# A change to a kernel

A Trainium2 kernel in raw Bass. Each change is traced through the code before it is run; then its result is given, and at the end why.

## The inputs

From the reference program:

~~~python
kernel_name = 'mk_decoder_preln_d1_seqx_r4_3567b8'
~~~

The reference program's inputs, by name, type and shape:

~~~text
x: float32 [64, 256, 256]
ctx_1024: float32 [64, 120, 256]
L0_attn_W: float32 [768, 256]
L0_attn_b: float32 [768]
L0_xattn_Wq: float32 [256, 256]
L0_xattn_Wkv: float32 [32, 256]
L0_xattn_Wc: float32 [256, 256]
L0_ffn_W_router: float32 [256, 4]
L0_ffn_W1: float32 [4, 256, 1024]
L0_ffn_b1: float32 [4, 1024]
L0_ffn_Wo: float32 [1024, 256]
L0_ffn_bo: float32 [256]
L0_ffn_ln_gamma: float32 [256]
L0_ffn_ln_beta: float32 [256]
~~~

## The kernel

This version passes the check below. Parts that the changes do not touch are left out, as marked.

~~~python
from contextlib import ExitStack
import concourse.bass as bass
from concourse import mybir
from concourse.alu_op_type import AluOpType as ALU
F32 = mybir.dt.float32
F32R = mybir.dt.float32r
BF16 = mybir.dt.bfloat16
U32 = mybir.dt.uint32
I32 = mybir.dt.int32
ACT = mybir.ActivationFunctionType
AX_X = mybir.AxisListType.X
P = 128
C = 256
KC = C // P
T = 256
NT = T // P
H = 16
D = C // H
HP = H // KC
M = 120
E = 4
I = 1024
NTERM = 6
KR = NTERM * D
# ... lines 25 to 29 left out
TS = TILE // P
MI = I // P
ROW = C + 1
# ... lines 33 to 41 left out
        self.sem = sem
        self.per_sequence = per_sequence
    def value(self, b, k=None):
        return b * self.per_sequence + (self.per_sequence if k is None else k)
def begun(b):
    return not isinstance(b, int) or b >= 0
def decoder_kernel(nc, x, ctxT, wqkvT, bqkT, bv, wqT, wkvT, wcT, w_router, w1, b1T, wo, bo, gamma, beta, consts, out):
    B = x.shape[0]
    assert B % 2 == 0 and B >= 8
    with ExitStack() as stack:
        def sb(name, shape, dt=F32):
            return stack.enter_context(nc.sbuf_tensor(name, shape, dt))
        def signal(name, per_sequence, step=1):
            return Signal(stack.enter_context(nc.semaphore(name)), per_sequence * step)
        def dma_signal(name, per_sequence):
            return [Signal(stack.enter_context(nc.semaphore(f"{name}{par}")), 16 * per_sequence) for par in range(2)]
        def semaphore(name):
            return stack.enter_context(nc.semaphore(name))
        psum = stack.enter_context(nc.psum_tensor("psum", [P, 8, 512], F32))
        S_BANKS, ST_BANKS, Y_BANKS, MISC_BANKS = (0, 1), (2, 3), (4, 5), (6, 7)
        ROOM = B * T + TILE
        rows_dram = nc.dram_tensor("rows_dram", (E * ROOM + TILE, ROW), F32).ap()
# ... lines 64 to 75 left out
        ident = consts_sb[:, 0:P]
# ... lines 77 to 79 left out
        bqk_sb = sb("bqk_sb", [P, 2 * KC])
        bv_sb = sb("bv_sb", [P, C])
        wq_sb = sb("wq_sb", [P, KC, C])
        wmk_sb = sb("wmk_sb", [P, KC, KR])
        wmv_sb = sb("wmv_sb", [P, KC, D])
        wc_sb = sb("wc_sb", [P, KC, C])
# ... lines 86 to 92 left out
        padding = sb("padding", [P, TS, ROW])
# ... lines 94 to 119 left out
        KP = during_attention("KP", [P, 2, H, T], BF16)
        V = during_attention("V", [P, 2, NT, H, 2 * D])
# ... lines 122 to 124 left out
        PA = during_attention("PA", [P, H, T])
        PB = during_attention("PB", [P, H, P])
# ... lines 127 to 130 left out
        cz = during_attention("cz", [P, NT, C])
# ... lines 132 to 138 left out
        QC = during_attention("QC", [P, 2, H, T], BF16)
# ... lines 140 to 147 left out
        cv = during_attention("cv", [P, 2, D])
        VC = during_attention("VC", [P, 2, 2 * D])
# ... lines 150 to 162 left out
        x2 = during_attention("x2", [P, 2, NT, ROW])
        rz = during_attention("rz", [P, NT, C])
# ... lines 165 to 167 left out
        rrstd = during_attention("rrstd", [P, NT])
        wr_sb = during_attention("wr_sb", [P, KC, E])
        before_bf = during_attention("before_bf", [P, P], BF16)
        prefer = consts_sb[:, 3 * P + M + 3:3 * P + M + 3 + E]
        greatest = during_attention("greatest", [P, NT])
        equal = during_attention("equal", [P, NT, E])
        chosen = during_attention("chosen", [P, NT, E])
        chosen_bf = during_attention("chosen_bf", [P, NT, E], BF16)
        place = during_attention("place", [P, NT, E])
        row_no = during_attention("row_no", [P, NT])
        row_u = during_attention("row_u", [P, 2, NT], U32)
        w1_in = during_attention("w1_in", [P, 2, W1_COLS])
# ... lines 180 to 185 stand in the diff
        w1_high = sb("w1_high", [P, 2, KC, I], F32R)
        w1_low = sb("w1_low", [P, 2, KC, I], F32R)
        wo_high = sb("wo_high", [P, MI, C], F32R)
        wo_low = sb("wo_low", [P, MI, C], F32R)
        fzT_high = sb("fzT_high", [P, KC, TILE], F32R)
        fzT_low = sb("fzT_low", [P, KC, TILE], F32R)
        hT_high = sb("hT_high", [P, MI, TILE], F32R)
        hT_low = sb("hT_low", [P, MI, TILE], F32R)
        fz = sb("fz", [P, TS, C])
        zb = sb("zb", [P, 2, TS, C])
        xb = sb("xb", [P, 2, TS, C])
        ysum = sb("ysum", [P, TS, C])
        final = sb("final", [P, 2, TS, C])
        fx = sb("fx", [P, 2, TS, ROW])
# ... lines 200 to 208 left out
        plan_step = semaphore("plan_step")
        padding_made = semaphore("padding_made")
        padded = semaphore("padded")
# ... lines 212 to 230 left out
        wo_split = semaphore("wo_split")
# ... lines 232 to 236 left out
        rzT_made = signal("rzT_made", 1)
        rzT_copied = signal("rzT_copied", 1)
        logits_made = signal("logits_made", 1)
        rank_made = signal("rank_made", 1)
        ln3_step = signal("ln3_step", 3 * NT)
        ln3_rstd = signal("ln3_rstd", 2)
        route_step = signal("route_step", 6)
        number_made = signal("number_made", 1)
        place_step = signal("place_step", 5)
        consts_in = semaphore("consts_in")
        consts_ready = semaphore("consts_ready")
# ... lines 248 to 256 stand in the diff
        x_loaded = dma_signal("x_loaded", 1)
        xres_loaded = dma_signal("xres_loaded", 1)
        ctx_loaded = dma_signal("ctx_loaded", KC)
        q_packed = dma_signal("q_packed", NTERM)
        k_packed = dma_signal("k_packed", NTERM)
        mx_packed = dma_signal("mx_packed", 2)
        cq_packed = dma_signal("cq_packed", NTERM)
        cmx_packed = dma_signal("cmx_packed", 2)
        xT_made = signal("xT_made", 1)
        q_made = signal("q_made", 1)
        k_made = signal("k_made", 1)
# ... lines 268 to 325 left out
        ln1_rstd = signal("ln1_rstd", 2)
        ln2_rstd = signal("ln2_rstd", 2)
        q_low = signal("q_low", 1)
# ... lines 329 to 331 left out
        passed_sp = semaphore("passed_sp")
        passed_pool = semaphore("passed_pool")
        passed_dve = semaphore("passed_dve")
        passed_act = semaphore("passed_act")
        def steps(eng, body):
            for i in range(-1, B + LAGS):
                body(i, i % 2)
        def runs(i, lag):
            return not isinstance(i, int) or 0 <= i - lag < B
        def tile_steps(eng, body):
            for k in range(4):
                body(k, k % 2)
            end = TILES - 1 - (TILES - 1) % 2
            with eng.Fori(4, end, 2) as k:
                body(k, 0)
                body(k + 1, 1)
            for k in range(end, TILES + 2):
                body(k, k % 2)
# ... lines 350 to 376 stand in the diff
                    sp.sem_inc(passed_sp, 1)
                sp.dma_start(x_in[:, par], x[bass.ds(b % B, 1)].rearrange("o (t p) c -> p (o t) c", p=P)).then_inc(x_loaded[par].sem, 16)
            def pack(b, par, terms, part, parts, ready, packed, dst, reader):
                sp.wait_ge(ready.sem, ready.value(b))
                sp.sem_inc(passed_sp, 1)
                if part == 0 and begun(b - 2):
                    sp.wait_ge(reader.sem, reader.value(b - 2))
                    sp.sem_inc(passed_sp, 1)
                for t in range(NTERM):
                    if terms[t] == part:
                        sp.dma_start(dst[D * t:D * t + D, par].rearrange("d h n -> d (h n)"), parts[:, part, :]).then_inc(packed[par].sem, 16)
            def load_residual(b, par):
# ... lines 389 to 392 left out
            def load_ctx(b, par):
# ... lines 394 to 396 left out
                for c in range(KC):
                    sp.dma_start(ctx_sb[:, par, c, :], by_dim(ctxT[bass.ds(b, 1)].rearrange("o r m -> (o r) m"), c)).then_inc(ctx_loaded[par].sem, 16)
# ... lines 399 to 405 left out
            def send_self_max(b, par):
# ... lines 407 to 410 left out
                for part in range(2):
                    sp.dma_start(QP[KR + part:KR + part + 1, par], mxT[H * part:H * part + H, :]).then_inc(mx_packed[par].sem, 16)
            def send_cross_max(b, par):
                sp.wait_ge(cmxT_copied.sem, cmxT_copied.value(b))
                sp.sem_inc(passed_sp, 1)
                for part in range(2):
                    sp.dma_start(QC[KR + 1 + part:KR + 2 + part, par], cmxT[H * part:H * part + H, :]).then_inc(cmx_packed[par].sem, 16)
# ... lines 418 to 427 left out
            def body(i, par):
                if runs(i, 0):
                    pack(i, par, K_PARTS, 0, k_parts, k_high, k_packed, KP, st_made)
                if runs(i, 1):
                    send_self_max(i - 1, 1 - par)
                if runs(i, -2) and begun(i):
                    load_x(i + 2, par)
                if runs(i, 0):
                    pack(i, par, K_PARTS, 1, k_parts, k_mid, k_packed, KP, st_made)
                    pack(i, par, K_PARTS, 2, k_parts, k_low, k_packed, KP, st_made)
# ... lines 438 to 441 left out
                    load_ctx(i - 1, 1 - par)
                    store_w1_piece(i - 1, 1 - par)
                if runs(i, 0):
                    load_w1_piece(i, par)
                if runs(i, 2):
                    pack(i - 2, par, Q_PARTS, 0, cq_parts, cq_high, cq_packed, QC, cst_made)
                if runs(i, 3):
                    send_cross_max(i - 3, 1 - par)
                if runs(i, 2):
                    pack(i - 2, par, Q_PARTS, 1, cq_parts, cq_mid, cq_packed, QC, cst_made)
                    pack(i - 2, par, Q_PARTS, 2, cq_parts, cq_low, cq_packed, QC, cst_made)
                if runs(i, -1):
# ... lines 454 to 467 stand in the diff
            sp.wait_ge(place_step.sem, place_step.value(B - 1))
            sp.wait_ge(kc_step.sem, kc_step.value(B - 1))
            sp.wait_ge(ln3_rstd.sem, ln3_rstd.value(B - 1))
            for par in range(2):
                sp.wait_ge(x_loaded[par].sem, x_loaded[par].value(B // 2 - 1))
                sp.wait_ge(rows_sent[par].sem, rows_sent[par].value(B // 2 - 1))
            for par in range(2):
                sp.wait_ge(w1_piece_out[par].sem, w1_piece_out[par].value(B // 2 - 1))
            sp.wait_ge(plan_step, PLAN_STEPS)
            sp.wait_ge(padding_made, 2)
            for e in range(E):
                start = sp.value_load(next_u[0:1, e:e + 1], min_val=e * ROOM, max_val=e * ROOM + B * T)
                sp.dma_start(rows_dram[bass.ds(start, TILE)].rearrange("(p j) c -> p (j c)", p=P), padding[:].rearrange("p j c -> p (j c)")).then_inc(padded, 16)
            sp.dma_start(rows_dram[E * ROOM:E * ROOM + TILE].rearrange("(p j) c -> p (j c)", p=P), padding[:].rearrange("p j c -> p (j c)")).then_inc(padded, 16)
# ... lines 482 to 508 left out
        def _(pe):
            def latest(*readers):
                for sig, b, k in readers:
                    if not isinstance(b, int) or 0 <= b < B:
                        return sig.sem, sig.value(b, k)
                return consts_ready, VECTOR_CONSTS
            def transpose(dst, src, identity):
                return pe.transpose(dst, src, identity)
            def project(bank, lhs, rhs, width, m):
                for kc in range(KC):
                    last = pe.matmul(psum[:, bank, m * width:(m + 1) * width], lhs(kc, m), rhs(kc), start=(kc == 0), stop=(kc == KC - 1))
                return last
            def turn_z(b, bank, src, ready, made):
                pe.wait_ge(ready.sem, ready.value(b))
                for c in range(KC):
                    for t in range(NT):
                        last = transpose(psum[:, bank, c * T + t * P:c * T + (t + 1) * P], src[:, t, c * P:(c + 1) * P], ident)
                last.then_inc(made.sem, 1)
            def project_q(b, m):
                if m == 0:
                    pe.wait_ge(zT_copied.sem, zT_copied.value(b))
                last = project(7, lambda kc, m: wqk_sb[:, kc, m * P:(m + 1) * P], lambda kc: zT[:, kc, :], T, m)
                if m == KC - 1:
                    last.then_inc(q_made.sem, 1)
            def project_k(b, m):
                if m == 0:
                    pe.wait_ge(q_rest_made.sem, q_rest_made.value(b))
                last = project(7, lambda kc, m: wqk_sb[:, kc, C + m * P:C + (m + 1) * P], lambda kc: zT[:, kc, :], T, m)
                if m == KC - 1:
                    last.then_inc(k_made.sem, 1)
            def project_v(i):
                pe.wait_ge(*latest((place_step, i - 5, 5), (czT_copied, i - 3, 1)))
                for t in range(NT):
                    last = project(6, lambda kc, m: zT[:, kc, m * P:(m + 1) * P], lambda kc: wv_sb[:, kc, :], C, t)
                last.then_inc(v_made.sem, 1)
            def self_for_max(i, q, n):
# ... lines 545 to 552 left out
                if n < 4:
                    for j in range(4):
                        h = 4 * n + j
                        pe.matmul(psum[:, bank, j * P:(j + 1) * P], QP[0:KR, q, h, 0:P], KP[0:KR, q, h, 0:P], start=(j == 0), stop=False, skip_group_check=True)
                    diagonal = psum[:, bank, :]
                    masks = 4
                else:
                    for j in range(2):
                        h = 2 * (n - 4) + j
                        pe.matmul(psum[:, bank, j * T:(j + 1) * T], QP[0:KR, q, h, P:T], KP[0:KR, q, h, :], start=(j == 0), stop=False, skip_group_check=True)
                    diagonal = psum[:, bank, :].rearrange("p (j k) -> p j k", j=2)[:, :, P:T]
                    masks = 2
                pe.matmul(diagonal, ident_bf[:], mask_s[:].unsqueeze(1).broadcast_to([P, masks, P]), start=False, stop=True, skip_group_check=True).then_inc(s_made.sem, 1)
# ... lines 566 to 570 left out
            def self_scores(i, par, n):
                b, q = i - 1, 1 - par
                KS = KR + 2
# ... lines 574 to 581 left out
                if r < 2:
                    for j in range(2):
                        h = 4 * g + 2 * r + j
                        pe.matmul(psum[:, bank, j * T:(j + 1) * T], KP[0:KS, q, h, 0:P], QP[0:KS, q, h, :], start=(j == 0), stop=False, skip_group_check=True)
                    diagonal = psum[:, bank, :].rearrange("p (j k) -> p j k", j=2)[:, :, 0:P]
                    masks = 2
                else:
                    for j in range(4):
                        h = 4 * g + j
                        pe.matmul(psum[:, bank, j * P:(j + 1) * P], KP[0:KS, q, h, P:T], QP[0:KS, q, h, P:T], start=(j == 0), stop=False, skip_group_check=True)
                    diagonal = psum[:, bank, :]
                    masks = 4
                pe.matmul(diagonal, ident_bf[:], mask_t[:].unsqueeze(1).broadcast_to([P, masks, P]), start=False, stop=True, skip_group_check=True).then_inc(st_made.sem, 1)
# ... lines 595 to 609 left out
            def turn_y(b, n, copied, made, src, bank):
                pe.wait_ge(copied.sem, copied.value(b, n + 1))
                for t in range(NT):
                    for j in range(2):
                        last = transpose(psum[:, bank, (2 * t + j) * P:(2 * t + j + 1) * P], src[:, 2 * n + j, t * P:(t + 1) * P], ident)
                last.then_inc(made.sem, 1)
            def project_ctx(i, q):
# ... lines 617 to 619 left out
                for kc in range(KC):
                    pe.matmul(psum[0:KR, 4, 0:M], wmk_sb[:, kc, :], ctx_sb[:, q, kc, :], start=(kc == 0), stop=(kc == KC - 1))
                for kc in range(KC):
                    last = pe.matmul(psum[0:M, 4, P:P + D], ctx_sb[:, q, kc, :], wmv_sb[:, kc, :], start=(kc == 0), stop=(kc == KC - 1))
                last.then_inc(ckv_made.sem, 1)
            def project_cq(i, m):
# ... lines 626 to 628 left out
                last = project(4, lambda kc, m: wq_sb[:, kc, m * P:(m + 1) * P], lambda kc: czT[:, kc, :], T, m)
                if m == KC - 1:
                    last.then_inc(cq_made.sem, 1)
            def match(i, par):
                pe.wait_ge(*latest((cyT_copied, i - 4, 2), (mxT_copied, i - 1, 1), (y_scaled, i - 2, 2)))
                pe.wait_ge(cq_copied.sem, cq_copied.value(i - 2))
                for t in range(NT):
                    last = project(5, lambda kc, m: cqT[:, kc * T + m * P:kc * T + (m + 1) * P], lambda kc: ctx_sb[:, par, kc, :], M, t)
# ... lines 637 to 646 left out
            def cross_for_max(i, q, n):
                b = i - 3
                KS = KR + 1
# ... lines 650 to 659 left out
                for j in range(4):
                    last = pe.matmul(psum[:, bank, j * M:(j + 1) * M], QC[0:KS, q, 4 * g + j, t * P:(t + 1) * P], KCx[0:KS, q, 0:M], start=True, stop=True)
                last.then_inc(cs_made.sem, 1)
            def cross_scores(b, q, n, free):
                KS = KR + 3
# ... lines 665 to 672 left out
                pe.matmul(psum[0:M, bank, :], KCx[0:KS, q, 0:M], QC[0:KS, q, 2 * n:2 * n + 2, :], start=True, stop=True).then_inc(cst_made.sem, 1)
# ... lines 674 to 682 left out
            def project_out(b, t):
                if t == 0:
                    pe.wait_ge(cyC_copied.sem, cyC_copied.value(b))
                last = project(6, lambda kc, m: cyC[:, kc, m * P:(m + 1) * P], lambda kc: wc_sb[:, kc, :], C, t)
                if t == NT - 1:
                    last.then_inc(o_made.sem, 1)
            def logits(i):
                b = i - 4
                pe.wait_ge(rzT_copied.sem, rzT_copied.value(b))
                for t in range(NT):
                    for kc in range(KC):
                        last = pe.matmul(psum[:, 6, t * E:(t + 1) * E], rzT[:, kc, t * P:(t + 1) * P], wr_sb[:, kc, :], start=(kc == 0), stop=(kc == KC - 1))
                last.then_inc(logits_made.sem, 1)
            def rank(i):
                b = i - 4
                pe.wait_ge(route_step.sem, route_step.value(b))
                pe.matmul(psum[:, 6, 0:E], before_bf[:], chosen_bf[:, 0, :], start=True, stop=True)
                pe.matmul(psum[:, 6, E:2 * E], before_bf[:], chosen_bf[:, 1, :], start=True, stop=False)
                pe.matmul(psum[:, 6, E:2 * E], ones_bf[:], chosen_bf[:, 0, :], start=False, stop=True)
# ... lines 702 to 708 stand in the diff
                for n in range(SLOTS):
                    if n < 8 and runs(i, 3):
                        cross_for_max(i, 1 - par, n)
                    if n >= 8 and runs(i, 0):
                        self_for_max(i, par, n - 8)
                    if n < 4 and runs(i, 4):
                        cross_scores(i - 4, par, 4 + n, None)
                    if 4 <= n < 16 and runs(i, 1):
                        self_scores(i, par, n - 4)
                    if n >= 16 and runs(i, 3):
                        cross_scores(i - 3, 1 - par, n - 16, latest((exp_done, i - 1, n - 5), (cexp_done, i - 4, n - 9)))
                    if n == 0 and runs(i, 0):
# ... lines 721 to 738 left out
                    if n == 5 and runs(i, 2):
                        pe.wait_ge(*latest((v_copied, i, 1), (place_step, i - 5, 5)))
                        turn_z(i - 2, 6, cz, ln2_step, czT_made)
# ... lines 742 to 776 left out
                    if n == 15 and runs(i, 4):
                        turn_z(i - 4, 6, rz, ln3_step, rzT_made)
                    if n == 16 and runs(i, -1):
                        project_q(i + 1, 1)
                    if n == 17 and runs(i, 1):
                        self_values(i, par, 3)
                    if n == 17 and runs(i, 4):
                        logits(i)
                    if n == 19 and runs(i, -1):
                        project_k(i + 1, 0)
                    if n == 19 and runs(i, 1):
                        turn_y(i - 1, 1, yT_copied, yt_made, yT, 5)
                    if n == 19 and runs(i, 4):
# ... lines 790 to 795 stand in the diff
            pe.wait_ge(rzT_copied.sem, rzT_copied.value(B - 1))
            pe.wait_ge(place_step.sem, place_step.value(B - 1))
            pe.wait_ge(kc_step.sem, kc_step.value(B - 1))
            pe.wait_ge(ln3_rstd.sem, ln3_rstd.value(B - 1))
            for par in range(2):
                pe.wait_ge(x_loaded[par].sem, x_loaded[par].value(B // 2 - 1))
                pe.wait_ge(rows_sent[par].sem, rows_sent[par].value(B // 2 - 1))
            def turn_tile(k, par):
                pe.wait_ge(fln_step.sem, fln_step.value(k))
                for kc in range(KC):
                    if begun(k - 1):
                        pe.wait_ge(z_low_made.sem, z_low_made.value(k - 1, kc + 1))
                    for j in range(TS):
                        last = transpose(psum[:, 6 + kc, j * P:(j + 1) * P], fz[:, j, kc * P:(kc + 1) * P], ident)
                    last.then_inc(fzT_made.sem, 1)
            def widen(k, par):
# ... lines 812 to 814 left out
                for m in range(MI):
# ... lines 816 to 820 left out
                    cols = slice(m * P, (m + 1) * P)
                    products = [pair for kc in range(KC) for pair in (
                        (w1_low[:, q, kc, cols], fzT_high[:, kc, :]),
                        (w1_high[:, q, kc, cols], fzT_low[:, kc, :]),
                        (w1_high[:, q, kc, cols], fzT_high[:, kc, :]))]
                    for n, (lhs, rhs) in enumerate(products):
                        last = pe.matmul(psum[:, bank, :], lhs, rhs, start=(n == 0), stop=(n == len(products) - 1))
                    last.then_inc(h_made.sem, 1)
            def narrow(k, par):
# ... lines 830 to 832 left out
                for half in range(2):
                    if begun(b - 1):
                        pe.wait_ge(ysum_made.sem, ysum_made.value(b - 1, half + 1))
                    for j in range(2):
                        for m in range(MI):
                            if half == 0 and j == 0:
                                pe.wait_ge(h_low_made.sem, h_low_made.value(b, m + 1))
                            rows = slice((2 * half + j) * P, (2 * half + j + 1) * P)
                            for n, (lhs, rhs) in enumerate(((hT_low[:, m, rows], wo_high[:, m, :]), (hT_high[:, m, rows], wo_low[:, m, :]), (hT_high[:, m, rows], wo_high[:, m, :]))):
                                last = pe.matmul(psum[:, 4 + half, j * C:(j + 1) * C], lhs, rhs, start=(m == 0 and n == 0), stop=(m == MI - 1 and n == 2))
# ... lines 843 to 852 left out
        def _(act):
            def copy(dst, src):
                return act.activation(dst, src, ACT.Copy)
            def copy_z(b, made, free, dst, bank, copied):
# ... lines 857 to 859 left out
                copy(dst[:].rearrange("p c n -> p (c n)"), psum[:, bank, :]).then_inc(copied.sem, 1)
            def add_bias(b, before, made, packed, parts, high, bank, bias):
# ... lines 862 to 864 left out
                for c in range(KC):
                    last = act.activation(parts[:, 0, c * T:(c + 1) * T], psum[:, bank, c * T:(c + 1) * T], ACT.Identity, bias=bqk_sb[:, bias + c:bias + c + 1])
                last.then_inc(high.sem, 1)
            def round_rest(b, made, parts, rest, mid):
                act.wait_ge(made.sem, made.value(b))
                copy(parts[:, 1, :], rest[:]).then_inc(mid.sem, 1)
            def copy_max(b, par, made, packed, mx_t, bank, copied):
# ... lines 872 to 874 left out
                copy(mx_t[:], psum[0:2 * H, bank, 0:T // 2].bitcast(BF16)).then_inc(copied.sem, 1)
            def self_exp(b, n):
# ... lines 877 to 880 left out
                if r < 2:
                    h = 4 * g + 2 * r
                    dst = PA[:, h:h + 2, :].rearrange("p h n -> p (h n)")
                else:
                    dst = PB[:, 4 * g:4 * g + 4, :].rearrange("p h n -> p (h n)")
                act.activation(dst, psum[:, ST_BANKS[n % 2], :], ACT.Exp, scale=D ** -0.5).then_inc(exp_done.sem, 1)
            def cross_exp(b, n):
# ... lines 888 to 890 left out
                act.activation(PC[0:M, 2 * n:2 * n + 2, :].rearrange("p h n -> p (h n)"), psum[0:M, ST_BANKS[n % 2], :], ACT.Exp, scale=D ** -0.5).then_inc(cexp_done.sem, 1)
            def copy_y(b, n, made, turned, dst, copied):
# ... lines 893 to 895 left out
                copy(dst[:, 2 * n:2 * n + 2, :].rearrange("p g n -> p (g n)"), psum[:, Y_BANKS[n], :]).then_inc(copied.sem, 1)
            def copy_ctx(i, par):
# ... lines 898 to 903 left out
                copy(kc32[0:KR, :], psum[0:KR, 4, 0:M]).then_inc(ckv_copied.sem, 1)
                copy(cv[0:M, par, :], psum[0:M, 4, P:P + D]).then_inc(ckv_copied.sem, 1)
            def copy_cq(i, par):
# ... lines 907 to 911 left out
                copy(cqT[:], psum[:, 4, :]).then_inc(cq_copied.sem, 1)
# ... lines 913 to 915 left out
                copy(cq_parts[:, 0, :], cqT[:]).then_inc(cq_high.sem, 1)
            def body(i, par):
                for n in range(SLOTS):
# ... lines 919 to 943 left out
                        copy_max(i - 3, 1 - par, cmxT_made, cmx_packed, cmxT, 7, cmxT_copied)
                    if n == 10 and runs(i, 2):
                        round_rest(i - 2, cq_rest_made, cq_parts, cq_rest, cq_mid)
                    if n == 11 and runs(i, 1):
                        copy_y(i - 1, 0, pv_made, yt_made, yT, yT_copied)
                    if n == 12 and runs(i, -1):
                        copy_z(i + 1, xT_made, v_made, zT, 7, zT_copied)
                    if n == 15 and runs(i, 4):
                        copy_z(i - 4, rzT_made, logits_made, rzT, 6, rzT_copied)
                    if n == 16 and runs(i, -1):
                        add_bias(i + 1, par, q_made, q_packed, q_parts, q_high, 7, 0)
                    if n == 17 and runs(i, 1):
# ... lines 956 to 966 stand in the diff
            act.wait_ge(place_step.sem, place_step.value(B - 1))
            act.wait_ge(kc_step.sem, kc_step.value(B - 1))
            act.wait_ge(ln3_rstd.sem, ln3_rstd.value(B - 1))
            for par in range(2):
                act.wait_ge(x_loaded[par].sem, x_loaded[par].value(B // 2 - 1))
                act.wait_ge(rows_sent[par].sem, rows_sent[par].value(B // 2 - 1))
            def tile_body(k, par):
                if tile_runs(k, 1):
                    b, q = k - 1, 1 - par
                    act.wait_ge(w1_loaded[q].sem, w1_loaded[q].value(b // 2))
                    if begun(b - 1):
# ... lines 978 to 982 left out
                if tile_runs(k, 0):
                    if begun(k - 1):
                        act.wait_ge(h_made.sem, h_made.value(k - 1))
                    for kc in range(KC):
                        act.wait_ge(fzT_made.sem, fzT_made.value(k, kc + 1))
                        copy(fzT_high[:, kc, :], psum[:, 6 + kc, :]).then_inc(z_high_made.sem, 1)
            tile_steps(act, tile_body)
        @block.vector
        def _(dve):
# ... lines 992 to 1005 left out
            assert made[0] == VECTOR_CONSTS
            def ln_statistics(b, src, st, mean_var, step, NT=NT):
                for t in range(NT):
                    dve.bn_stats(st[:, t, :], src[:, t, :]).then_inc(step.sem, 1)
# ... lines 1010 to 1013 left out
            def ln_normalize(b, src, dst, mean_var, step, rs, rstd_made, NT=NT):
                dve.wait_ge(rstd_made.sem, rstd_made.value(b))
                for t in range(NT):
                    dve.tensor_scalar(dst[:, t, :], src[:, t, :], mean_var[:, t, 0:1], rs[:, t:t + 1], ALU.subtract, ALU.mult).then_inc(step.sem, 1)
# ... lines 1018 to 1039 left out
            def ln1_normalize(b, par):
                if begun(b - 1):
                    dve.wait_ge(xT_made.sem, xT_made.value(b - 1))
                ln_normalize(b, x_in[:, par], z, mv, ln1_step, rstd, ln1_rstd)
            def subtract_high(b, high, low, mid, parts, rest, bank, bias, rest_made):
# ... lines 1045 to 1048 left out
                for c in range(KC):
                    cols = slice(c * T, (c + 1) * T)
                    last = dve.scalar_tensor_tensor(rest[:, cols], psum[:, bank, cols], bqk_sb[:, bias + c:bias + c + 1], parts[:, 0, cols], ALU.add, ALU.subtract)
                last.then_inc(rest_made.sem, 1)
            def add_v_bias(i, par):
# ... lines 1054 to 1056 left out
                for t in range(NT):
                    last = dve.tensor_tensor(V[:, par, t, :, 0:D], psum[:, 6, t * C:(t + 1) * C].rearrange("p (h d) -> p h d", h=H),
                                             bv_sb[:].rearrange("p (h d) -> p h d", h=H), ALU.add)
                last.then_inc(v_copied.sem, 1)
            def scale_rows(b, n, made, free, rs, summed, dst, scaled, bank):
                heads = psum[:, bank, :].rearrange("p (t h e) -> p t h e", t=NT, e=2 * D)
                half = slice(n * (H // 2), (n + 1) * (H // 2))
                dve.wait_ge(made.sem, made.value(b, n + 1))
                dve.reciprocal(rs[:, :, half], heads[:, :, :, D]).then_inc(summed.sem, 1)
# ... lines 1066 to 1068 left out
                dve.tensor_tensor(dst[:, :, n * P:(n + 1) * P].rearrange("p t (h d) -> p t h d", d=D), heads[:, :, :, 0:D],
                                  rs[:, :, half].unsqueeze(3).broadcast_to([P, NT, H // 2, D]), ALU.mult).then_inc(scaled.sem, 1)
# ... lines 1071 to 1078 left out
            def ln2_normalize(b, q):
                if begun(b - 1):
                    dve.wait_ge(czT_made.sem, czT_made.value(b - 1))
                ln_normalize(b, x1[:, q], cz, cmv, ln2_step, crstd, ln2_rstd)
# ... lines 1083 to 1106 left out
            def weigh(i, par):
# ... lines 1108 to 1112 left out
                dve.tensor_scalar(KCx[KR:KR + 1, par, 0:M], psum[KR:KR + 1, 4, P:P + M], 0.0, NEG, ALU.is_equal, ALU.mult).then_inc(kmask_made.sem, 1)
# ... lines 1114 to 1117 left out
                dve.tensor_scalar(VC[0:M, par, 0:D], cv[0:M, par, :], cnt_sb[0:M, 0:1], None, ALU.mult).then_inc(vc_made.sem, 1)
                dve.tensor_copy(VC[0:M, par, D:D + 1], cnt_sb[0:M, :]).then_inc(vc_made.sem, 1)
# ... lines 1120 to 1127 left out
            def ln3_normalize(i, par):
# ... lines 1129 to 1131 left out
                ln_normalize(b, x2[:, q, :, 0:C], rz, rmv, ln3_step, rrstd, ln3_rstd)
            def route(i, par):
# ... lines 1134 to 1136 left out
                def spread(a):
                    return a[:].unsqueeze(2).broadcast_to([P, NT, E])
# ... lines 1139 to 1142 left out
                dve.tensor_tensor(equal[:], equal[:], prefer.unsqueeze(1).broadcast_to([P, NT, E]), ALU.mult).then_inc(route_step.sem, 1)
# ... lines 1144 to 1151 left out
            def find_rows(i, par):
# ... lines 1153 to 1156 left out
                dve.tensor_tensor(place[:], psum[:, 6, 0:NT * E].rearrange("p (t e) -> p t e", t=NT), next_row[:].unsqueeze(1).broadcast_to([P, NT, E]), ALU.add).then_inc(place_step.sem, 1)
# ... lines 1158 to 1203 left out
                        scale_rows(i - 1, 0, yt_made, None, rsum, rsum_made, y, y_scaled, 4)
                    if n == 17 and runs(i, -1):
                        subtract_high(i + 1, q_high, q_low, q_mid, q_parts, q_rest, 7, 0, q_rest_made)
                    if n == 18 and runs(i, 4):
                        route(i, par)
                    if n == 19 and runs(i, 0):
                        split_max(i, max_done, negmax, mx2, mxT_made, mx_split)
                    if n == 19 and runs(i, 4):
                        find_rows(i, par)
            dve.wait_ge(consts_ready, VECTOR_CONSTS)
            ln1_statistics(0, 0)
# ... lines 1215 to 1220 stand in the diff
                ins.then_inc(plan_step, 1)
                planned[0] += 1
                dve.wait_ge(plan_step, planned[0])
            first_row = consts_sb[:, NEXT_ROW:NEXT_ROW + E]
            tile_nos = consts_sb[:, TILE_NOS:TILE_NOS + TILES]
            dve.wait_ge(place_step.sem, place_step.value(B - 1))
            plan(dve.tensor_tensor(count_f[:], next_row[:], first_row, ALU.subtract))
            plan(dve.tensor_scalar(count_i[:], count_f[:], float(TILE - 1), None, ALU.add))
            plan(dve.tensor_scalar(count_i[:], count_i[:], TILE.bit_length() - 1, None, ALU.logical_shift_right))
            plan(dve.tensor_copy(tiles_f[:], count_i[:]))
            plan(dve.tensor_scalar(jump[:], tiles_f[:], -float(TILE), float(ROOM), ALU.mult, ALU.add))
            for e in range(1, E):
                plan(dve.tensor_tensor(tiles_f[:, e:e + 1], tiles_f[:, e:e + 1], tiles_f[:, e - 1:e], ALU.add))
            plan(dve.tensor_scalar(tile_row[:], tile_nos, float(TILE), None, ALU.mult))
# ... lines 1235 to 1237 left out
                if e:
                    plan(dve.tensor_tensor(tile_expert[:], tile_expert[:] if e > 1 else past[:, 0, :], past[:, e, :], ALU.add))
            plan(dve.tensor_scalar(tile_row_u[:, 0:TILES], tile_row[:], float(E * ROOM), None, ALU.min))
            plan(dve.tensor_scalar(tile_expert_u[:, 0:TILES], tile_expert[:], float(E - 1), None, ALU.min))
            plan(dve.tensor_copy(next_u[:], next_row[:]))
            assert planned[0] == PLAN_STEPS
            dve.wait_ge(rank_made.sem, rank_made.value(B - 1))
            dve.wait_ge(rzT_copied.sem, rzT_copied.value(B - 1))
            dve.wait_ge(place_step.sem, place_step.value(B - 1))
            dve.wait_ge(kc_step.sem, kc_step.value(B - 1))
            dve.wait_ge(ln3_rstd.sem, ln3_rstd.value(B - 1))
# ... lines 1249 to 1255 stand in the diff
                for n in range(2):
                    dve.wait_ge(wo_split, n + 1)
                    dve.tensor_tensor(wo_low[:, 4 * n:4 * n + 4, :], wo_sb[:, 4 * n:4 * n + 4, :], wo_high[:, 4 * n:4 * n + 4, :], ALU.subtract).then_inc(wo_split, 1)
            def tile_statistics(k, par):
                dve.wait_ge(fx_loaded[par].sem, fx_loaded[par].value(k // 2))
                ln_statistics(k, fx[:, par, :, 0:C], fstats, fmv, fln_step, TS)
            def tile_normalize(k, par):
                if begun(k - 1):
                    dve.wait_ge(fzT_made.sem, fzT_made.value(k - 1))
                    dve.wait_ge(zb_made.sem, zb_made.value(k - 1))
                ln_normalize(k, fx[:, par, :, 0:C], fz, fmv, fln_step, frstd, fln_rstd, TS)
            def split_z(k, par):
                for kc in range(KC):
                    dve.wait_ge(z_high_made.sem, z_high_made.value(k, kc + 1))
                    dve.tensor_tensor(fzT_low[:, kc, :], psum[:, 6 + kc, :], fzT_high[:, kc, :], ALU.subtract).then_inc(z_low_made.sem, 1)
# ... lines 1271 to 1273 left out
            def add_z(b, par):
# ... lines 1275 to 1277 left out
                for half in range(2):
                    dve.wait_ge(ffn_made.sem, ffn_made.value(b, half + 1))
                    dve.tensor_tensor(ysum[:, 2 * half:2 * half + 2, :], psum[:, 4 + half, :].rearrange("p (j c) -> p j c", j=2), zb[:, par, 2 * half:2 * half + 2, :], ALU.add).then_inc(ysum_made.sem, 1)
            def out_statistics(b, rows):
                for j in rows:
# ... lines 1283 to 1289 left out
            def center(b, rows):
                for j in rows:
# ... lines 1292 to 1307 left out
            def tile_body(k, par):
# ... lines 1309 to 1321 left out
                if isinstance(k, int) and k == 0:
# ... lines 1323 to 1335 left out
        def _(pool):
# ... lines 1337 to 1354 left out
            def split_k(i, par):
                b, q = i - 2, par
                R = slice(0, KR)
# ... lines 1358 to 1373 left out
                for k, op in enumerate(chain):
# ... lines 1375 to 1386 left out
                pool.sem_inc(passed_pool, 1)
                pool.tensor_tensor(w1_rest[:, par], w1_in[:, par], w1_up[:, par], ALU.subtract).then_inc(w1_piece_split.sem, 1)
            def make_low(b, mid, parts, rest, low):
                pool.wait_ge(mid.sem, mid.value(b))
                pool.sem_inc(passed_pool, 1)
                pool.tensor_tensor(parts[:, 2, :], rest[:], parts[:, 1, :], ALU.subtract).then_inc(low.sem, 1)
            def body(i, par):
                if runs(i, 2):
                    root(i - 2, ln2_step, cmv, crstd, ln2_rstd, LN_EPS)
                if runs(i, 0):
                    make_low(i, k_mid, k_parts, k_rest, k_low)
                if runs(i, 2):
# ... lines 1399 to 1404 stand in the diff
                    root(i - 4, ln3_step, rmv, rrstd, ln3_rstd, LN_EPS)
                if runs(i, 0):
                    split_w1_piece(i, par)
                if runs(i, -1):
# ... lines 1409 to 1414 stand in the diff
            pool.wait_ge(gpsimd_consts, 1)
            pool.memset(V[:, 0, :, :, D:D + 1], 1.0).then_inc(gpsimd_consts, 1)
            pool.wait_ge(gpsimd_consts, 2)
            pool.memset(V[:, 1, :, :, D:D + 1], 1.0).then_inc(gpsimd_consts, 1)
            pool.wait_ge(gpsimd_consts, 3)
            pool.memset(VC[:], 0.0).then_inc(gpsimd_consts, 1)
# ... lines 1421 to 1435 stand in the diff
            pool.wait_ge(place_step.sem, place_step.value(B - 1))
            pool.wait_ge(kc_step.sem, kc_step.value(B - 1))
            pool.wait_ge(ln3_rstd.sem, ln3_rstd.value(B - 1))
            for par in range(2):
                pool.wait_ge(x_loaded[par].sem, x_loaded[par].value(B // 2 - 1))
                pool.wait_ge(rows_sent[par].sem, rows_sent[par].value(B // 2 - 1))
            def send_tile(b, par):
                pool.wait_ge(numbers_made.sem, numbers_made.value(b))
                pool.sem_inc(passed_pool, 1)
                for j in range(TS):
                    pool.wait_ge(final_made.sem, final_made.value(b, j + 1))
                    pool.sem_inc(passed_pool, 1)
                    pool.indirect_dma_start(out=out.rearrange("b t c -> (b t) c"), out_offset=bass.IndirectOffsetOnAxis(ap=number_u[:, par, j:j + 1], axis=0),
                                            in_=final[:, par, j, :], in_offset=None, bounds_check=B * T - 1, oob_is_err=False).then_inc(sent[par].sem, 16)
            def tile_body(k, par):
                if tile_runs(k, 0):
# ... lines 1452 to 1456 left out
                    pool.tensor_tensor(zb[:, par], fz[:], bo_sb[:].unsqueeze(1).broadcast_to([P, TS, C]), ALU.add).then_inc(zb_made.sem, 1)
# ... lines 1458 to 1461 left out
                if tile_runs(k, 0):
# ... lines 1463 to 1467 left out
                    pool.tensor_tensor(xb[:, par], fx[:, par, :, 0:C], beta_sb[:].unsqueeze(1).broadcast_to([P, TS, C]), ALU.add).then_inc(xb_made.sem, 1)
# ... lines 1469 to 1487 left out
def layout(inputs):
# ... lines 1489 to 1500 left out
    for t, part in enumerate(K_PARTS):
        consts[D * t:D * t + D, 3 * P + M + part] = 1.0
# ... lines 1503 to 1507 left out
    return {
# ... lines 1509 to 1511 left out
        "bqkT": c(i["L0_attn_b"][:2 * C].reshape(2 * KC, P).T),
        "bv": c(i["L0_attn_b"][2 * C:].reshape(1, C)),
        "wqT": c(i["L0_xattn_Wq"].T),
        "wkvT": c(i["L0_xattn_Wkv"].T),
        "wcT": c(i["L0_xattn_Wc"].T),
        "w_router": c(i["L0_ffn_W_router"]),
# ... lines 1518 to 1525 left out
~~~

## The check

Each version is built for the chip and then run in the instruction-level simulator with its race detector on. The run must end, and the outputs must be finite and agree with the reference within bounds. A version can fail by a data race, a semaphore race, a deadlock, NaN or inf, wrong values, a read of memory that it has not written, or a refusal by the build. The simulator fills memory that was never written with NaN and refuses most reads of bytes that still belong to an earlier tile. The race detector takes semaphore waits and drains, with what follows from them, as order. Queue order serves between TensorE's matmuls and transposes, except in the row-tile case below; on another engine it does not order a compute instruction's write after an earlier compute instruction's read, whatever the distance. It also counts as data races, when nothing orders them, two engines on one PSUM bank and 32-partition quadrant, reads included; two matmuls from different row tiles of one tiling mode into one bank and quadrant; and two Pool instructions in which different Q7 cores both read or both write the same 16 partitions, the cores being counted from each operand's start partition. A wait on an engine's compute instruction covers its earlier compute instructions. Most reads of SBUF or PSUM bytes last written under another tensor's name are refused, padding included.

## Change 1, to the kernel above

~~~diff
--- before.py
+++ after.py
@@ -180,6 +180,8 @@
         w1_up = during_attention("w1_up", [P, 2, W1_COLS], F32R)
         w1_rest = during_attention("w1_rest", [P, 2, W1_COLS], F32R)
         wqk_in = PA[:].rearrange("p h n -> p (h n)")[:, 0:KC * 2 * C].rearrange("p (c n) -> p c n", c=KC)
+        bias_row = rz[0:1].rearrange("p t c -> p (t c)")
+        bias_by_dim = cz[0:1].rearrange("p t c -> p (t c)")
         wq_in = PC[:].rearrange("p h n -> p (h n)")[:, 0:KC * C].rearrange("p (c n) -> p c n", c=KC)
         attention_stack.close()
         hT = sb("hT", [P, MI, TILE])
@@ -248,9 +250,14 @@
         VECTOR_CONSTS = 9
         gpsimd_consts = semaphore("gpsimd_consts")
         GPSIMD_CONSTS = 7
-        N_FIRST_LOADS = 3 + 2 * KC * HP
+        N_FIRST_LOADS = 3 + 2 * KC
         first_weights_in = semaphore("first_weights_in")
-        N_WEIGHT_LOADS = 7 + KC * (1 + NTERM)
+        N_WEIGHT_LOADS = 3 + KC * (1 + NTERM)
+        bias_ordered = semaphore("bias_ordered")
+        bias_turned = semaphore("bias_turned")
+        bias_made = semaphore("bias_made")
+        N_LATE_LOADS = 4
+        late_weights_in = semaphore("late_weights_in")
         wqk_by_dim = semaphore("wqk_by_dim")
         wq_by_dim = semaphore("wq_by_dim")
         weights_in = semaphore("weights_in")
@@ -350,27 +357,24 @@
         def tile_runs(k, lag):
             return not isinstance(k, int) or 0 <= k - lag < TILES
         block = stack.enter_context(nc.Block())
+        def by_dim(rows, c):
+            return rows.rearrange("(h c d) n -> c d h n", c=KC, d=D)[c]
         @block.sync
         def _(sp):
-            def by_dim(rows, c):
-                return rows.rearrange("(h c d) n -> c d h n", c=KC, d=D)[c]
             sp.dma_start(consts_sb[:], consts).then_inc(consts_in, 16)
-            setup = [
+            first_loads = [
                 (wqk_in, wqkvT[:, 0:2 * C].rearrange("(c p) n -> p c n", p=P)),
+            ] + [(bias_row[:, n * P:(n + 1) * P], bqkT[:, n].unsqueeze(0)) for n in range(2 * KC)] + [
                 (wv_sb[:], wqkvT[:, 2 * C:3 * C].rearrange("(c p) n -> p c n", p=P)),
                 (bv_sb[:], bv.broadcast_to([P, C])),
-            ] + [(bqk_sb[h:P:HP, w * KC + c:w * KC + c + 1], bqkT.rearrange("(b c d) (w a) -> w a b c d", c=KC, d=D, w=2)[w, h // (HP // KC), h % (HP // KC), c].unsqueeze(1))
-                 for w in range(2) for c in range(KC) for h in range(HP)] + [
-                (wq_in, wqT.rearrange("(c p) n -> p c n", p=P)),
-                (wc_sb[:], wcT.rearrange("(c p) n -> p c n", p=P)),
+            ]
+            late_loads = [
                 (wo_sb[:], wo.rearrange("(m p) n -> p m n", p=P)),
                 (bo_sb[:], bo.broadcast_to([P, C])),
                 (gamma_sb[:], gamma.broadcast_to([P, C])),
                 (beta_sb[:], beta.broadcast_to([P, C])),
-                (wr_sb[:], w_router.rearrange("(c p) n -> p c n", p=P)),
-            ] + [(wmv_sb[:, c, :], by_dim(wkvT, c)[:, :, D:2 * D]) for c in range(KC)] + [
-                (wmk_sb[:, c, D * t:D * t + D], by_dim(wkvT, c)[:, :, 0:D]) for t in range(NTERM) for c in range(KC)]
-            assert len(setup) == N_FIRST_LOADS + N_WEIGHT_LOADS
+            ]
+            assert len(first_loads) == N_FIRST_LOADS and len(late_loads) == N_LATE_LOADS
             def load_x(b, par):
                 if begun(b - 2):
                     sp.wait_ge(ln1_step.sem, ln1_step.value(b - 2))
@@ -454,14 +458,13 @@
                     pack(i + 1, 1 - par, Q_PARTS, 0, q_parts, q_high, q_packed, QP, st_made)
                     pack(i + 1, 1 - par, Q_PARTS, 1, q_parts, q_mid, q_packed, QP, st_made)
                     pack(i + 1, 1 - par, Q_PARTS, 2, q_parts, q_low, q_packed, QP, st_made)
+                if i == 4:
+                    for dst, src in late_loads:
+                        sp.dma_start(dst, src).then_inc(late_weights_in, 16)
             load_x(0, 0)
-            for n, (dst, src) in enumerate(setup):
-                if n < N_FIRST_LOADS:
-                    sp.dma_start(dst, src, allow_slow_non_contiguous=True).then_inc(first_weights_in, 16)
-                else:
-                    sp.dma_start(dst, src).then_inc(weights_in, 16)
-                if n == N_FIRST_LOADS - 1:
-                    load_x(1, 1)
+            for dst, src in first_loads:
+                sp.dma_start(dst, src, allow_slow_non_contiguous=True).then_inc(first_weights_in, 16)
+            load_x(1, 1)
             steps(sp, body)
             sp.wait_ge(rank_made.sem, rank_made.value(B - 1))
             sp.wait_ge(rzT_copied.sem, rzT_copied.value(B - 1))
@@ -702,7 +705,9 @@
                 pe.matmul(psum[:, 6, 2 * E:3 * E], ones_bf[:], chosen_bf[:, 0, :], start=True, stop=False)
                 pe.matmul(psum[:, 6, 2 * E:3 * E], ones_bf[:], chosen_bf[:, 1, :], start=False, stop=True).then_inc(rank_made.sem, 1)
             def body(i, par):
-                if isinstance(i, int) and i == 1:
+                if i == 1:
+                    pe.wait_ge(gpsimd_consts, 6)
+                if i == 2:
                     pe.wait_ge(weights_in, 16 * N_WEIGHT_LOADS)
                     pe.wait_ge(wq_by_dim, KC)
                     pe.wait_ge(gpsimd_consts, GPSIMD_CONSTS)
@@ -790,6 +795,10 @@
                         rank(i)
             pe.wait_ge(consts_ready, VECTOR_CONSTS)
             pe.wait_ge(first_weights_in, 16 * N_FIRST_LOADS)
+            pe.wait_ge(bias_ordered, 2)
+            for n in range(2 * KC):
+                last = transpose(psum[:, 0, n:n + 1], bias_by_dim[:, n * P:(n + 1) * P], ident[0:1, 0:1])
+            last.then_inc(bias_turned, 1)
             pe.wait_ge(wqk_by_dim, 2 * KC)
             steps(pe, body)
             pe.wait_ge(rank_made.sem, rank_made.value(B - 1))
@@ -956,11 +965,23 @@
                         copy_y(i - 1, 1, pv_made, yt_made, yT, yT_copied)
                     if n == 18 and runs(i, -1):
                         round_rest(i + 1, q_rest_made, q_parts, q_rest, q_mid)
+            weight_loads = [
+                (wq_in, wqT.rearrange("(c p) n -> p c n", p=P)),
+                (wc_sb[:], wcT.rearrange("(c p) n -> p c n", p=P)),
+                (wr_sb[:], w_router.rearrange("(c p) n -> p c n", p=P)),
+            ] + [(wmv_sb[:, c, :], by_dim(wkvT, c)[:, :, D:2 * D]) for c in range(KC)] + [
+                (wmk_sb[:, c, D * t:D * t + D], by_dim(wkvT, c)[:, :, 0:D]) for t in range(NTERM) for c in range(KC)]
+            assert len(weight_loads) == N_WEIGHT_LOADS
+            for dst, src in weight_loads:
+                act.dma_start(dst, src).then_inc(weights_in, 16)
             act.wait_ge(first_weights_in, 16 * N_FIRST_LOADS)
             for kc in range(KC):
                 for w in range(2):
                     copy(wqk_sb[:, kc, w * C:(w + 1) * C].rearrange("p (c d h) -> p c d h", c=KC, d=D),
                          wqk_in[:, kc, w * C:(w + 1) * C].rearrange("p (h c d) -> p c d h", c=KC, d=D)).then_inc(wqk_by_dim, 1)
+            act.wait_ge(bias_turned, 1)
+            copy(bqk_sb[:], psum[:, 0, 0:2 * KC]).then_inc(bias_made, 1)
+            act.wait_ge(bias_made, 1)
             steps(act, body)
             act.wait_ge(rank_made.sem, rank_made.value(B - 1))
             act.wait_ge(rzT_copied.sem, rzT_copied.value(B - 1))
@@ -1215,6 +1236,10 @@
             ln1_normalize(0, 0)
             dve.wait_ge(gpsimd_consts, 3)
             dve.wait_ge(first_weights_in, 16 * N_FIRST_LOADS)
+            for w in range(2):
+                half = slice(w * C, (w + 1) * C)
+                dve.tensor_copy(bias_by_dim[:, half].rearrange("o (c d h) -> o c d h", c=KC, d=D), bias_row[:, half].rearrange("o (h c d) -> o c d h", c=KC, d=D)).then_inc(bias_ordered, 1)
+            dve.wait_ge(bias_made, 1)
             steps(dve, body)
             planned = [0]
             def plan(ins):
@@ -1249,7 +1274,7 @@
             for par in range(2):
                 dve.wait_ge(x_loaded[par].sem, x_loaded[par].value(B // 2 - 1))
                 dve.wait_ge(rows_sent[par].sem, rows_sent[par].value(B // 2 - 1))
-            dve.wait_ge(weights_in, 16 * N_WEIGHT_LOADS)
+            dve.wait_ge(late_weights_in, 16 * N_LATE_LOADS)
             def split_wo():
                 for n in range(2):
                     dve.tensor_copy(wo_high[:, 4 * n:4 * n + 4, :], wo_sb[:, 4 * n:4 * n + 4, :]).then_inc(wo_split, 1)
@@ -1399,6 +1424,8 @@
                     split_k(i, par)
                 if runs(i, -1) and begun(i):
                     root(i + 1, ln1_step, mv, rstd, ln1_rstd, LN_EPS)
+                if i == 0:
+                    second_constants()
                 if runs(i, 2):
                     make_low(i - 2, cq_mid, cq_parts, cq_rest, cq_low)
                 if runs(i, 4):
@@ -1409,6 +1436,14 @@
                     make_low(i + 1, q_mid, q_parts, q_rest, q_low)
                 if runs(i, 4):
                     send_rows(i, par)
+            def second_constants():
+                pool.wait_ge(gpsimd_consts, 6)
+                pool.wait_ge(weights_in, 16 * N_WEIGHT_LOADS)
+                for kc in range(KC):
+                    pool.tensor_copy(wq_sb[:, kc, :].rearrange("p (c d h) -> p c d h", c=KC, d=D), wq_in[:, kc, :].rearrange("p (h c d) -> p c d h", c=KC, d=D)).then_inc(wq_by_dim, 1)
+                pool.memset(QC[KR:KR + 1], 1.0).then_inc(gpsimd_consts, 1)
+                pool.memset(padding[:, :, 0:C], 0.0).then_inc(padding_made, 1)
+                pool.memset(padding[:, :, C:ROW], float(B * T)).then_inc(padding_made, 1)
             pool.wait_ge(consts_ready, VECTOR_CONSTS)
             root(0, ln1_step, mv, rstd, ln1_rstd, LN_EPS)
             pool.memset(V[:], 0.0).then_inc(gpsimd_consts, 1)
@@ -1421,15 +1456,7 @@
             pool.wait_ge(gpsimd_consts, 4)
             pool.memset(KCx[KR:P], 1.0).then_inc(gpsimd_consts, 1)
             pool.wait_ge(gpsimd_consts, 5)
-            pool.memset(QC[KR:KR + 1], 1.0).then_inc(gpsimd_consts, 1)
-            pool.wait_ge(gpsimd_consts, 6)
             pool.memset(KP[KR:P], 1.0).then_inc(gpsimd_consts, 1)
-            pool.wait_ge(gpsimd_consts, GPSIMD_CONSTS)
-            pool.wait_ge(weights_in, 16 * N_WEIGHT_LOADS)
-            for kc in range(KC):
-                pool.tensor_copy(wq_sb[:, kc, :].rearrange("p (c d h) -> p c d h", c=KC, d=D), wq_in[:, kc, :].rearrange("p (h c d) -> p c d h", c=KC, d=D)).then_inc(wq_by_dim, 1)
-            pool.memset(padding[:, :, 0:C], 0.0).then_inc(padding_made, 1)
-            pool.memset(padding[:, :, C:ROW], float(B * T)).then_inc(padding_made, 1)
             steps(pool, body)
             pool.wait_ge(rank_made.sem, rank_made.value(B - 1))
             pool.wait_ge(rzT_copied.sem, rzT_copied.value(B - 1))
~~~

### Trace

1. The hunks, in order.
- H1: new views `bias_row` = partition 0 of `rz`, `bias_by_dim` = partition 0 of `cz`, each [1, 512] fp32.
- H2: `N_FIRST_LOADS` 7, `N_WEIGHT_LOADS` 17, `N_LATE_LOADS` 4; new semaphores `bias_ordered`, `bias_turned`, `bias_made`, `late_weights_in`.
- H3: `by_dim` moves out; `first_loads` loads `bqkT` columns into `bias_row`; `wo_sb`, `bo_sb`, `gamma_sb`, `beta_sb` become `late_loads`.
- H4: SP issues `late_loads` at `i == 4`.
- H5: PE waits `gpsimd_consts` 6 at `i == 1`; `weights_in`, `wq_by_dim`, `gpsimd_consts` 7 at `i == 2`.
- H6: PE transposes `bias_by_dim` into `psum[:, 0, 0:4]`.
- H7: ACT issues the 17 weight loads and copies bank 0 into `bqk_sb`.
- H8: DVE reorders `bias_row` into `bias_by_dim`, waits `bias_made`.
- H9: DVE waits `late_weights_in` in place of `weights_in`.
- H10 to H12: Pool's `wq_sb` copies, the `QC` memset and the `padding` memsets move into `second_constants()`, called at `i == 0`.

2. Counts. `first_loads`: 1 + 4 + 2 = 7, wait value 112. `weight_loads`: 3 + 2 + 12 = 17 = 3 + 2·7, wait value 272. `late_loads`: 4, wait value 64. Each semaphore is waited only at its full total, so no partial count stands for a landed DMA. `gpsimd_consts`: V 1, 2, 3, VC 4, KCx 5, KP now 6, QC 7 in `second_constants`, which first waits for 6. The total stays 7.

3. Bias order. `bqkT` is `b[:512].reshape(4, P).T`, so `bqkT[r, n] = b[128n + r]` and `bias_row[j] = b[j]`. The DVE copy puts source index `w·256 + 32h'`-style strides aside: input `(h c d)` with c=2, d=16 gives h=8 and flat index 32h + 16c + d; output `(c d h)` gives 128c + 8d + h. After the transpose, column n = 2w + c, partition p = 8d + h holds `b[256w + 32h + 16c + d]`. The old load: partition `h + 8d`, column `2w + c`, source row (h%4)·32 + 16c + d, column 2w + h//4, which is `b[256w + 128(h//4) + 32(h%4) + 16c + d] = b[256w + 32h + 16c + d]`. For w=1, c=0, d=3, h=5 both give 256 + 160 + 3 = 419. The values agree.

4. Legality. The transpose takes an fp32 [1, 128] SBUF operand with `ident[0:1, 0:1]`, both at partition 0, and writes fp32 [128, 1] to PSUM. The DMA source `bqkT[:, n].unsqueeze(0)` is strided and carries `allow_slow_non_contiguous=True`: 128 one-element descriptors. The weight loads are plain fp32 copies as before, now from ACT, which the Trainium skill, "DMA: Bandwidth & Descriptors", counts as an HWDGE issuer. The views are of `rz` and `cz` under their own names.

5. Can the bias chain deadlock? DVE copies after `first_weights_in` 112 and `gpsimd_consts` 3, increments `bias_ordered` to 2. PE waits 2, transposes, increments `bias_turned`. ACT waits 1, copies, increments `bias_made`; ACT and DVE wait 1. Pool's prologue needs only `consts_ready` and DVE's earlier `ln1_statistics(0, 0)`. No cycle forms.

6. Later users of `rz`, `cz`, bank 0. `ln2_normalize` and `ln3_normalize` write `cz` and `rz` on DVE after `dve.wait_ge(bias_made, 1)`, which follows PE's read of `cz` and, through `bias_ordered`, DVE's read of `rz`. `add_bias` reads `bqk_sb` behind `act.wait_ge(bias_made, 1)`; `subtract_high` behind the DVE wait.

7. PE's next write to bank 0 (an `S_BANKS` member) against ACT's read. The first such write is `self_for_max(0, 0, 0)` at i=0, n=8. At i=−1 PE runs `project_k(0, 0)` with `pe.wait_ge(q_rest_made.sem, ...)`, incremented by DVE's `subtract_high` after its `bias_made` wait. That orders the write after ACT's copy. During i=−1 PE uses bank 7, a different bank.

8. Does PE use anything at i=1 that the moved waits used to cover? At i=1 the lag-1 work includes `self_scores`, reading `KP[0:KS]` with KS = 98 rows, covered by `gpsimd_consts` 6, and `self_values`, reading V, covered too. SP runs `load_ctx(i - 1, 1 - par)` at lag 1, so `project_ctx(i, q)`, which reads `wmk_sb` and `wmv_sb`, could be called at lag 1 or lag 2. `match(i, par)` reads `ctx_sb[:, par]` for sequence i−2; `split_k` and `copy_ctx(i, par)` are lag 2. The call site of `project_ctx` is left out. If it runs at i=1, the late part is still covered transitively only where Pool's post-`second_constants` signals reach PE.

9. That transitive path. Pool at i=0 waits `weights_in` 272, then `make_low(1, q_mid, ..., q_low)` increments `q_low`; SP's `pack` waits on it and increments `q_packed`; `self_for_max(1, ...)` at n=8 consumes `QP`, its waits left out. So from n=8 of i=1 the weights are probably ordered regardless; earlier slots rest on unseen call sites.

10. Pool neighbours. `second_constants` sits after `make_low(0, k_mid, ...)` and `root(1, ln1_step, ...)`. It waits only on its own counter and on ACT's DMAs, issued before any ACT wait, so it cannot block for ever. The `wq_sb` copies read and write all 128 partitions core for core. `pool.memset(QC[KR:KR + 1], 1.0)` starts at partition 96; counted from the start partition, core 0 writes partition 96, while in the 128-partition copies just before it core 6 writes partitions 96 to 111 of `wq_sb`, and in the `padding` memsets just after it core 6 writes the same partitions of `padding`. Before the change the QC memset was fenced by `wait_ge(gpsimd_consts, 5)` and `wait_ge(gpsimd_consts, 6)`, and the KP memset by `wait_ge(gpsimd_consts, GPSIMD_CONSTS)`. Now no wait lies between the `wq_sb` copy, the QC memset and the padding memset.

11. Does the check count this? Its rule names two Pool instructions in which different Q7 cores both write the same 16 partitions, cores counted from each operand's start partition. The copy for kc=1 has core 6 writing group 96 to 111; the QC memset has core 0 writing partition 96. The rule as stated asks for the same partitions, not the same bytes. The Trainium skill, "GPSIMD Engine Reference", warns that consecutive Pool instructions are no barrier between cores. The `.then_inc(wq_by_dim, 1)` is never waited on Pool, and `gpsimd_consts` 7 is not waited before the padding memsets. The pair is unordered. The KP memset (6) is similarly followed by body work: at i=−1 `split_w1_piece` does not run and `make_low(0, q_mid, ...)` waits only `q_mid`, writing `q_parts` over 128 partitions; PE, ACT and DVE before i=1 wait no further than count 3, so that pair is unordered as well, and comes earlier.

12. Late loads. DVE waits 64 before the tile phase. `bo_sb` and `beta_sb` are read by Pool in `tile_body`, whose waits are partly left out; any wait on DVE's tile signals covers them. `wq_in` lives in `PC`, first rewritten by `cross_exp` at lag 3, behind PE's `wq_by_dim` wait at i=2.

13. Weighing. Counts, bias values and the new semaphore chain hold. The removed Pool waits leave the memsets starting at partition 96 unordered against full-width Pool writes, on every schedule: KP against the first `make_low`, then QC against the `wq_sb` copy and the padding memsets. The unseen `project_ctx` call is a lesser, possible race. The forecast is a data race on Pool.

Verdict before the run: it fails with a data race (chance of passing: 30 in 100).

### Result

The version failed with a data race.

~~~text
RaceCondition: Serialization hazard (Pool instruction with Q7 core 0 writing SBUF partitions 96-111 then Pool instruction with Q7 core 6 writing SBUF partitions 96-111): the earlier instruction is Pool instruction #13 and engine Pool is only synchronized with Pool instructions through #12 when the current instruction issues; two Q7 cores both reading, or both writing, the same 16 SBUF partitions at the same time can corrupt data and hang the Pool engine (seen on trn2 hardware). Make the Pool engine wait for the earlier instruction's completion before it issues the current one.
Earlier instruction:
I-47601 :  PL Memset wait:S[gpsimd_consts]>=5 out=[dt.bfloat16@KP_set+786432:[[8192, 32], [1, 8192]]] mode=Const constant=16256  update:S[gpsimd_consts]++1
Current instruction:
I-47604 :  PL TensorTensor out=[dt.bfloat16@q_parts_set+1024:[[1536, 128], [1, 512]]] in=[dt.float32@q_rest_set:[[512, 128], [1, 512]], dt.bfloat16@q_parts_set+512:[[1536, 128], [1, 512]]] op=AluOpType.subtract  update:S[q_low]++1
~~~

## Trying a fix

Step 11 found this fault: Pool instruction #13 is the KP memset, core 0 on partitions 96-111, and Pool is synchronized only through #12 when `make_low` (I-47604, core 6) issues. The QC memset of step 10 needs waits on both sides too.

~~~diff
--- before.py
+++ after.py
@@ -1442,5 +1442,7 @@
                 for kc in range(KC):
                     pool.tensor_copy(wq_sb[:, kc, :].rearrange("p (c d h) -> p c d h", c=KC, d=D), wq_in[:, kc, :].rearrange("p (h c d) -> p c d h", c=KC, d=D)).then_inc(wq_by_dim, 1)
+                pool.wait_ge(wq_by_dim, KC)
                 pool.memset(QC[KR:KR + 1], 1.0).then_inc(gpsimd_consts, 1)
+                pool.wait_ge(gpsimd_consts, GPSIMD_CONSTS)
                 pool.memset(padding[:, :, 0:C], 0.0).then_inc(padding_made, 1)
                 pool.memset(padding[:, :, C:ROW], float(B * T)).then_inc(padding_made, 1)
@@ -1458,4 +1460,5 @@
             pool.wait_ge(gpsimd_consts, 5)
             pool.memset(KP[KR:P], 1.0).then_inc(gpsimd_consts, 1)
+            pool.wait_ge(gpsimd_consts, 6)
             steps(pool, body)
             pool.wait_ge(rank_made.sem, rank_made.value(B - 1))
~~~

The KP memset now finishes before `make_low`; the QC memset starts after both `wq_sb` copies and finishes before the padding memsets. Each wait counts increments of earlier Pool instructions only: 6, `KC` = 2 and 7, so totals stay and no cycle forms. What remains is a fault hidden by this early stop, above all a `project_ctx` call at i=1, whose site is left out; its lag is likely 2, as with `match` and `copy_ctx`. Chance of passing: 82 in 100.

The patched version passed the check.

The run confirms that the patched version builds, ends and agrees with the reference, with no race left in the simulator; it was not run on a chip. The patch cures the fault. It gives up only Pool's run-on past the `KP` and `QC` memsets and past the `wq_sb` copies. The `pool.wait_ge(gpsimd_consts, 6)` left in `second_constants` is now redundant. The `QC` waits were not tested alone, so their need is not proven by a run.

## Why change 1 failed

The rule comes from the check: two unordered Pool instructions must not have different Q7 cores both reading, or both writing, one 16-partition group, cores being counted from each operand's start partition. Here both write. Before the change, `pool.wait_ge(gpsimd_consts, GPSIMD_CONSTS)` held Pool until the `KP` memset had completed, ahead of `steps(pool, body)`. The wait for 6 that the change put in `second_constants` is reached only at i = 0, after the first `make_low`.

The message reports corruption and hangs on trn2; this kernel was not run on a chip.

The trace in hindsight. Step 11 decided it, naming the `KP` memset against the first `make_low` and ranking that pair earliest, as reported. Its claim that PE, ACT and DVE wait no further than count 3 before i = 1 rested partly on left-out lines; the message bears out only that no wait reaching Pool before that `make_low` covered the `KP` memset, not the figure 3. Steps 5, 7, 8, 9 and 12 leaned on left-out bodies or call sites (`root`, the bank of `self_for_max`, `project_ctx`, `copy_ctx`, `cross_exp`). The second exposure, the `QC` memset of step 10, is fenced in the patched version; its failing alone was not run. The `project_ctx` doubt is settled for the simulator: the patched version leaves the TensorE waits unchanged and passes.

To carry over. When Pool setup code and its self-waits are moved, check each Pool write that starts at a nonzero partition, such as `KP[KR:P]`. A wait on completion or an explicit drain must still separate it from the Pool writes before and after it that give the same partitions to another core, even in other tensors. The same holds between two Pool reads.
